# Conditioned attention, then layers of rotary windowed attention and GELU-gated feed-forward

A Trainium2 kernel in raw Bass, and a series of changes to it. Each change is traced through the code, then its result is given.

The five engines run separate programs: `condition()` computes a conditioned attention over tiles of 128 rows, and each of `L` layers then runs `attention(l)` and `feed(l)`. Operands of the large matmuls are split into a high and a low part, and `three_passes` accumulates three products of them in PSUM. In `condition()` a tile of `c_x` is transposed into `bank[0]`, copied as two parts into `c_xT`, projected, transposed again through `bank[1]`, projected by `c_wo` and stored from `out_tiles`. Ordering between engines is by counted semaphores. Pool first adds `START` to every semaphore in `sems` and then raises `started`, and waits on the semaphores in `sems` are written as `START` plus a running count.

## The inputs

The reference program's inputs, by name, type and shape:

~~~text
x: float32 [2, 2048, 512]
cond_1024: float32 [2, 512]
L0_cond_Wq: float32 [512, 512]
L0_cond_bq: float32 [512]
L0_cond_Wk: float32 [512, 512]
L0_cond_bk: float32 [512]
L0_cond_Wv: float32 [512, 512]
L0_cond_bv: float32 [512]
L0_cond_Wo: float32 [512, 512]
L0_cond_bo: float32 [512]
L0_ffn_wqkv: float32 [2, 512, 1536]
L0_ffn_q_scale: float32 [2, 64]
L0_ffn_k_scale: float32 [2, 64]
L0_ffn_wo: float32 [2, 512, 512]
L0_ffn_ln_g: float32 [2, 512]
L0_ffn_ln_b: float32 [2, 512]
L0_ffn_w1: float32 [2, 512, 2730]
L0_ffn_b1: float32 [2, 2730]
L0_ffn_w2: float32 [2, 1365, 512]
L0_ffn_b2: float32 [2, 512]
~~~

## The kernel

This version passes the check below. Parts that the changes do not touch are left out, as marked.

~~~python
from contextlib import ExitStack
import numpy as np
import concourse.bass as bass
from concourse import mybir
F32 = mybir.dt.float32
F32R = mybir.dt.float32r
I32 = mybir.dt.int32
ALU = mybir.AluOpType
ACT = mybir.ActivationFunctionType
AX_X = mybir.AxisListType.X
P = 128
QUAD = 4
RSQRT_SEED = float(0x5F3759DF)
MASKED = -1.0e37
START = 1
def rope_tables(n, dim, window):
    half = np.arange(0, dim, 2, dtype=np.float32)
    inv_freq = (np.float32(1.0) / np.power(np.float32(10000.0), half / np.float32(dim))).astype(np.float32)
    t = np.arange(n, dtype=np.float32)
    freqs = t[:, None] * inv_freq[None, :]
    base = (half + np.float32(0.4 * dim)) / np.float32(1.4 * dim)
    power = (t - np.float32(n // 2)) / np.float32(window // 2)
# ... lines 23 to 34 left out
def adaln_ffn_program(nc, x, cond, wqT, bq, wk, bk, wvT, bv, woT, bo,
                      wqkv, q_scale, k_scale, wo, ln_g, ln_b, w1, b1, w2, b2, out):
    B, N, D = x.shape
    L, _, QKV = wqkv.shape
    HD = q_scale.shape[1]
    INNER = QKV // 3
    H = INNER // HD
    HID = w2.shape[1]
    CH = 16
    CHD = D // CH
    KT_ = D // P
    PAIRS = INNER // P
    TB = N // P
    TILES = B * TB
    BLOCKS = TILES // QUAD
    BPB = TB // QUAD
    HM = -(-HID // P)
    ROWS = [min(P, HID - m * P) for m in range(HM)]
    WIN = 3
    SLOTS = QUAD + WIN - 1
    HALF = D // 2
    BROWS = N + 1
    SROWS = B * BROWS + QUAD * P + 1
    CW = HALF + CH // 2
# ... lines 59 to 66 left out
    x_in = nc.dram_tensor("x_layer_in", (SROWS, D), F32).ap()
    x_mid = nc.dram_tensor("x_after_attention", (SROWS, D), F32).ap()
    x_rows = x.rearrange("b n d -> (b n) d")
    out_rows = out.rearrange("b n d -> (b n) d")
    ctx = ExitStack()
    sems = []
    def sem(name):
        sems.append(ctx.enter_context(nc.semaphore(name)))
        return sems[-1]
    def sb_in(stack):
        return lambda name, shape, dt=F32: stack.enter_context(nc.sbuf_tensor(name, shape, dt))
    def pair(sb, name, shape):
        return sb(name + "_hi", shape, F32R), sb(name + "_lo", shape, F32R)
    with ctx:
        sb = sb_in(ctx)
        ident = sb("ident", [P, P])
        f_last_cell = sb("f_last_cell", [P, 1])
        out_tiles = sb("out_tiles", [P, 2, D])
        bank = [ctx.enter_context(nc.psum_tensor(f"bank{i}", [P, 512], F32)) for i in range(2)]
        pt_banks = ctx.enter_context(nc.psum_tensor("bank23", [P, 2, 512], F32))
        bank += [pt_banks[:, 0, :], pt_banks[:, 1, :]]
        bank += [ctx.enter_context(nc.psum_tensor(f"bank{i}", [P, 512], F32)) for i in range(4, 8)]
# ... lines 89 to 143 left out
            a_P = s("a_P", [P, 4, WIN * P])
            a_PT = pair(s, "a_PT", [P, 2, WIN * P])
        with ExitStack() as st:
            s = sb_in(st)
            f_h = s("f_h", [P, QUAD, D])
            f_res = s("f_res", [P, QUAD, D])
            f_x = s("f_x", [P, 2, D])
            f_stage1 = s("f_stage1", [P, 2, 2, KT_, P])
            f_stage2 = s("f_stage2", [P, 2, D])
            f_b2 = s("f_b2", [P, D])
            f_b1 = s("f_b1", [P, 2, HM])
            f_ln = s("f_ln", [P, 2, KT_])
            f_stats = s("f_stats", [P, QUAD, 6])
            f_mv = s("f_mv", [P, QUAD, 2])
            f_rs = s("f_rs", [P, 3, QUAD])
            f_w1 = pair(s, "f_w1", [P, KT_, 2 * HID])
            f_w2 = pair(s, "f_w2", [P, HM, D])
            f_hraw = s("f_hraw", [P, 2, QUAD * P])
            f_hT = pair(s, "f_hT", [P, 2, KT_, QUAD * P])
            f_gate = s("f_gate", [P, 2, QUAD * P])
            f_uraw = s("f_uraw", [P, 2, QUAD * P])
            f_u = pair(s, "f_u", [P, 2, QUAD * P])
        started = ctx.enter_context(nc.semaphore("started"))
        waits_over = {eng.engine: sem(f"waits_over{i}") for i, eng in enumerate((nc.sync, nc.tensor, nc.vector, nc.gpsimd))}
        ident_in = sem("ident_in"); zero_set = sem("zero_set"); pads_out = sem("pads_out")
        c_q_in = sem("c_q_in"); c_bk_in = sem("c_bk_in"); c_bias_in = sem("c_bias_in"); c_wq_in = sem("c_wq_in"); c_wk_in = sem("c_wk_in")
        c_wv_in = sem("c_wv_in"); c_wo_in = sem("c_wo_in"); c_x_in = [sem(f"c_x_in{i}") for i in range(QUAD)]
        c_bk_set = sem("c_bk_set"); c_q_mm = sem("c_q_mm"); c_q_set = sem("c_q_set"); c_A_mm = sem("c_A_mm")
        c_A_set = sem("c_A_set"); c_wvo_hi = sem("c_wvo_hi"); c_wvo_lo = sem("c_wvo_lo"); c_Ab_hi = sem("c_Ab_hi")
        c_Ab_lo = sem("c_Ab_lo"); c_xT_mm = sem("c_xT_mm"); c_xT_hi = sem("c_xT_hi"); c_xT_lo = sem("c_xT_lo")
        c_v_mm = sem("c_v_mm"); c_att_add = sem("c_att_add"); c_att_set = sem("c_att_set"); c_v_biased = sem("c_v_biased")
        c_ctx_set = sem("c_ctx_set"); c_ctxT_mm = sem("c_ctxT_mm"); c_ctxT_hi = sem("c_ctxT_hi")
        c_ctxT_lo = sem("c_ctxT_lo"); c_o_mm = sem("c_o_mm"); c_o_set = sem("c_o_set")
        c_stored = [sem(f"c_stored{i}") for i in range(2)]
        a_const_in = sem("a_const_in"); a_scale_in = sem("a_scale_in"); a_rope_in = sem("a_rope_in")
        a_stage_in = [sem(f"a_stage_in{i}") for i in range(2)]
        a_w_hi = sem("a_w_hi"); a_w_lo = sem("a_w_lo"); a_rope_set = sem("a_rope_set"); a_carry_zero = sem("a_carry_zero")
        a_h_in = [sem(f"a_h_in{i}") for i in range(QUAD)]; a_res_in = [sem(f"a_res_in{i}") for i in range(2)]
        a_hT_mm = sem("a_hT_mm"); a_hT_hi = sem("a_hT_hi"); a_hT_lo = sem("a_hT_lo")
        a_q_mm = sem("a_q_mm"); a_k_mm = sem("a_k_mm"); a_v_mm = sem("a_v_mm")
        a_q_copied = sem("a_q_copied"); a_q_squared = sem("a_q_squared")
        a_k_copied = sem("a_k_copied"); a_k_squared = sem("a_k_squared"); a_ss_set = sem("a_ss_set")
        a_rs_step = sem("a_rs_step"); a_norms_set = sem("a_norms_set")
        a_krot_step = sem("a_krot_step"); a_k_rotated = sem("a_k_rotated"); a_k_normed = sem("a_k_normed")
        a_qrot_step = sem("a_qrot_step"); a_q_rotated = sem("a_q_rotated")
# ... lines 189 to 207 left out
        STEPS = range(-3, TILES + 1)
        W_ORDER = (1, 0, 2, 3)
        SPLIT_BY_ACT = 3
        FHTS = (BLOCKS + 1) * KT_
        def row_of(block, tile):
            return (block * QUAD + tile) * P + block // BPB
        def row_of_tile(x):
            return x * P + x // TB
        def here(x):
            return 0 <= x < TILES
        def load_shifted(sp, src, dst, row, done):
            sp.dma_start(dst[:, 0:HALF], src[bass.ds(row + 1, P), 0:HALF]).then_inc(done, 16)
            sp.dma_start(dst[:, HALF:D], src[bass.ds(row, P), HALF:D]).then_inc(done, 16)
# ... lines 221 to 235 left out
        SLOT = {0: 0, 1: 1, 2: 2, 3: 3, 4: 4, 5: 5, T01: 6, 6: 7, T23: 8, 7: 9, 8: 10, 9: 11, 10: 12}
        assert HM == 11 and BLOCKS % 2 == 0
        def pair_of(u, what):
            return 4 + 2 * ((SLOT[what] + u * len(SLOT)) % 2)
        def waits_end(eng):
            eng.sem_inc(waits_over[eng.engine], 1)
        def three_passes(pe, dst, w, m, start, stop):
            pe.matmul(dst, w[0], m[0], start=start, stop=False)
            pe.matmul(dst, w[0], m[1], start=False, stop=False)
            return pe.matmul(dst, w[1], m[0], start=False, stop=stop)
        ctx.enter_context(nc.allow_non_contiguous_dma(reason="small vectors laid along the partitions"))
        block = ctx.enter_context(nc.Block())
        @block.sync
        def _(sp):
            def condition():
                for k in range(KT_):
                    sp.dma_start(c_wq[:, k, :], wqT[k * P:(k + 1) * P, :]).then_inc(c_wq_in, 16)
                    if k == 0:
                        sp.dma_start(c_cond[:], cond).then_inc(c_q_in, 16)
                sp.dma_start(ident[:], ident_dram).then_inc(ident_in, 16)
                sp.dma_start(c_x[:, 0, :], x_rows[0:P, :]).then_inc(c_x_in[0], 16)
                sp.dma_start(c_bq[:], bq.rearrange("(k p) -> p k", p=P)).then_inc(c_q_in, 16)
                sp.dma_start(c_headmask[:], headmask_dram.rearrange("p (k h) -> p k h", k=KT_)).then_inc(c_q_in, 16)
                sp.dma_start(c_wv_raw[:], wvT.rearrange("(k p) n -> p k n", p=P)).then_inc(c_wv_in, 16)
                for r in range(1, QUAD):
                    sp.dma_start(c_x[:, r, :], x_rows[r * P:(r + 1) * P, :]).then_inc(c_x_in[r], 16)
                sp.dma_start(c_bv[:], bv.unsqueeze(0).to_broadcast([P, D])).then_inc(c_bias_in, 16)
                sp.dma_start(c_bo[:], bo.unsqueeze(0).to_broadcast([P, D])).then_inc(c_bias_in, 16)
                sp.wait_ge(zero_set, START + 1)
                for scratch in (x_in, x_mid):
                    for b in range(B):
                        sp.dma_start(scratch[b * BROWS:b * BROWS + 1, :], zero[0:1, :]).then_inc(pads_out, 16)
                    for r in range(QUAD):
                        sp.dma_start(scratch[B * BROWS + r * P:B * BROWS + (r + 1) * P, :], zero[:]).then_inc(pads_out, 16)
                    sp.dma_start(scratch[SROWS - 1:SROWS, :], zero[0:1, :]).then_inc(pads_out, 16)
                sp.wait_ge(started, 1)
                for b in range(B):
                    for blk in range(0, BPB):
                        tile0 = (b * BPB + blk) * QUAD
                        for j in range(QUAD):
                            sp.wait_ge(c_o_set, START + tile0 + j + 1)
                            sp.dma_start(x_in[bass.ds(b * BROWS + 1 + (blk * QUAD + j) * P, P), :],
                                         out_tiles[:, j % 2, :]).then_inc(c_stored[j % 2], 16)
                            nxt = (b * BPB + blk + 1) if b + 1 < B else (b * BPB) + (blk + 1) % BPB
                            sp.wait_ge(c_xT_mm, START + tile0 + j + 1)
                            sp.dma_start(c_x[:, j, :], x_rows[bass.ds((nxt * QUAD + j) * P, P), :])\
                              .then_inc(c_x_in[j], 16)
                for i in range(2):
                    sp.wait_ge(c_stored[i], START + TILES // 2 * 16)
                for j in range(QUAD):
                    sp.wait_ge(c_x_in[j], START + (BLOCKS + 1) * 16)
                sp.wait_ge(pads_out, START + 16 * 2 * (B + QUAD + 1))
            def attention(l):
                for i in range(QUAD):
                    sp.wait_ge(f_stored[i], START + l * (BLOCKS * 32))
                    waits_end(sp)
                sp.wait_ge(f_hT_lo, START + l * FHTS)
                sp.wait_ge(f_hT_hi, START + l * FHTS)
# ... lines 294 to 357 left out
            def feed(l):
# ... lines 359 to 367 left out
                waits_end(sp)
                sp.sem_inc(a_over, 1)
                for w, v in ((0, ln_g), (1, ln_b)):
                    sp.dma_start(f_ln[:, w, :], v[bass.ds(l, 1), :].rearrange("a (k p) -> p (a k)", p=P)).then_inc(f_small_in, 16)
# ... lines 372 to 383 left out
                            sp.dma_start(f_b1[:, side, 0:HM - 1],
                                         b1[bass.ds(l, 1), c0:c0 + (HM - 1) * P].rearrange("a (m p) -> p (a m)", p=P))\
                              .then_inc(f_small_in, 16)
                            sp.dma_start(f_b1[0:ROWS[-1], side, HM - 1:HM],
                                         b1[bass.ds(l, 1), c0 + (HM - 1) * P:c0 + HID].rearrange("a p -> p a"))\
                              .then_inc(f_small_in, 16)
                        sp.dma_start(f_b2[:], b2[bass.ds(l, 1), :].to_broadcast([P, D])).then_inc(f_small_in, 16)
                for blk in range(0, BLOCKS):
                    n = l * BLOCKS + blk
                    for j in range(QUAD):
                        sp.wait_ge(f_stored[j], START + n * 32)
                        sp.dma_start(f_res[:, j, :], x_mid[bass.ds(row_of(blk, j) + 1, P), :])\
                          .then_inc(f_res_in[j], 16)
                    for j in range(QUAD):
                        sp.wait_ge(f_res_step, START + 2 * (n * QUAD + j - 2 + 1) if j >= 2 else START + 2 * n * QUAD)
                        sp.dma_start(f_x[:, j % 2, :], x_rows[bass.ds((blk * QUAD + j) * P, P), :])\
                          .then_inc(f_x_in[j % 2], 16)
                    for j in range(QUAD):
                        sp.wait_ge(f_out_set, START + n * QUAD + j + 1)
                        sp.dma_start(x_in[bass.ds(row_of(blk, j) + 1, P), :], f_res[:, j, :]).then_inc(f_stored[j], 16)
                        sp.dma_start(out_rows[bass.ds((blk * QUAD + j) * P, P), :], f_res[:, j, :])\
                          .then_inc(f_stored[j], 16)
            condition()
            for l in range(0, L):
                attention(l)
                feed(l)
            for i in range(QUAD):
                sp.wait_ge(f_stored[i], START + L * (BLOCKS * 32))
            sp.wait_ge(f_h_in, START + L * (BLOCKS + 1) * 32)
        @block.tensor
        def _(pe):
            def transpose_tile(dst, src):
                for k in range(KT_):
                    mm = pe.transpose(dst[:, k * P:(k + 1) * P], src[:, k * P:(k + 1) * P], ident[:])
                return mm
            def condition():
                pe.wait_ge(c_q_in, START + 3 * 16)
                pe.wait_ge(c_wq_in, START + KT_ * 16)
                for m in range(KT_):
                    for k in range(KT_):
                        mm = pe.matmul(bank[6][:, m * B:(m + 1) * B], c_wq[:, k, m * P:(m + 1) * P], c_cond[:, k, :],
                                       start=(k == 0), stop=(k == KT_ - 1))
                mm.then_inc(c_q_mm, 1)
                pe.wait_ge(ident_in, START + 16)
                pe.wait_ge(c_x_in[0], START + 16)
                transpose_tile(bank[0], c_x[:, 0, :]).then_inc(c_xT_mm, 1)
                pe.wait_ge(c_q_set, START + 2)
                pe.wait_ge(c_wk_in, START + 16)
                for k in range(KT_):
                    for m in range(KT_):
                        mm = pe.matmul(bank[1][:, k * B * CH:(k + 1) * B * CH], c_wk[:, m, k * P:(k + 1) * P],
                                       c_qblk[:, m, :, :].rearrange("p b h -> p (b h)"),
                                       start=(m == 0), stop=(m == KT_ - 1))
                pe.wait_ge(c_bk_set, START + 1)
                for m in range(KT_):
                    mm = pe.matmul(bank[2][:, 0:B * CH], c_bk_wide[:, m, :],
                                   c_qblk[:, m, :, :].rearrange("p b h -> p (b h)"),
                                   start=(m == 0), stop=(m == KT_ - 1))
                mm.then_inc(c_A_mm, 1)
                pe.wait_ge(started, 1)
                for b in range(B):
                    for blk in range(0, BPB):
                        t0 = (b * BPB + blk) * QUAD
                        n0 = b * BPB + blk
                        def x_T(j):
                            pe.wait_ge(c_x_in[j], START + (n0 + 1) * 16)
                            pe.wait_ge(c_xT_lo, START + t0 + j)
                            pe.wait_ge(c_xT_hi, START + t0 + j)
                            transpose_tile(bank[0], c_x[:, j, :]).then_inc(c_xT_mm, 1)
                        def v(j):
                            pe.wait_ge(c_xT_hi, START + t0 + j + 1)
                            pe.wait_ge(c_xT_lo, START + t0 + j + 1)
                            if j < 2:
                                pe.wait_ge(c_ctx_set, START + 2 * t0)
                            else:
                                pe.wait_ge(c_ctx_set, START + 2 * (t0 + j - 1))
                            for half in range(2):
                                for k in range(KT_):
                                    mm = three_passes(pe, bank[2 + 2 * (j % 2) + half][:, 0:CW],
                                                      [c_xT[i][:, j % 2, k, :] for i in range(2)],
                                                      [c_wv[i][:, k, half, :] for i in range(2)],
                                                      k == 0, k == KT_ - 1)
                                mm.then_inc(c_v_mm, 1)
                        def ctx_T(j):
                            pe.wait_ge(c_ctx_set, START + 2 * (t0 + j + 1))
                            pe.wait_ge(c_ctxT_lo, START + t0 + j)
                            pe.wait_ge(c_ctxT_hi, START + t0 + j)
                            transpose_tile(bank[1], c_ctx[:, j % 2, :]).then_inc(c_ctxT_mm, 1)
                        def o(j):
                            pe.wait_ge(c_ctxT_hi, START + t0 + j + 1)
                            pe.wait_ge(c_ctxT_lo, START + t0 + j + 1)
                            pe.wait_ge(c_wvo_hi, START + 2)
                            pe.wait_ge(c_wvo_lo, START + 2)
                            if j < 2:
                                pe.wait_ge(c_o_set, START + t0)
                            else:
                                pe.wait_ge(c_o_set, START + t0 + j - 1)
                            for k in range(KT_):
                                mm = three_passes(pe, bank[6 + j % 2][:],
                                                  [c_ctxT[i][:, j % 2, k, :] for i in range(2)],
                                                  [c_wo[i][:, k, :] for i in range(2)], k == 0, k == KT_ - 1)
                            mm.then_inc(c_o_mm, 1)
                        if t0 > 0:
                            x_T(0)
                        pe.wait_ge(c_Ab_hi, START + b + 1)
                        pe.wait_ge(c_Ab_lo, START + b + 1)
                        pe.wait_ge(c_wvo_hi, START + 1)
                        pe.wait_ge(c_wvo_lo, START + 1)
                        x_T(1)
                        v(0)
                        x_T(2)
                        v(1)
                        ctx_T(0)
                        x_T(3)
                        v(2)
                        ctx_T(1)
                        o(0)
                        v(3)
                        ctx_T(2)
                        o(1)
                        ctx_T(3)
                        o(2)
                        o(3)
            def attention(l):
                G = l * TILES
                turn, work = bank[6], bank[7]
                def h_T(x):
                    pe.wait_ge(a_h_in[x % QUAD], START + (l * BLOCKS + x // QUAD + 1) * 32)
                    if x == 1:
                        pe.wait_ge(a_hT_lo, START + G + 1)
# ... lines 514 to 645 left out
                def one_block(blk, u):
                    n = l * BLOCKS + blk
                    nh = l * FHTS + (blk + 1) * KT_
                    def up(m):
                        if m == 0:
                            pe.wait_ge(f_hT_hi, START + nh)
                            pe.wait_ge(f_hT_lo, START + nh)
                        if m >= 2:
                            pe.wait_ge(f_u_raw, START + n * HM + (m if m in (6, 7) else m - 1))
                        if m == 8:
                            pe.wait_ge(f_hT_raw, START + nh + KT_)
                        for which, dst, done in ((0, pair_of(u, m), f_a_mm), (1, pair_of(u, m) + 1, f_g_mm)):
                            pe.wait_ge(f_w1_hi, START + l * HM + m + 1)
                            pe.wait_ge(f_w1_lo, START + l * HM + m + 1)
                            c0 = which * HID + m * P
                            for k in range(KT_):
                                mm = three_passes(pe, bank[dst][0:ROWS[m], :],
                                                  [f_w1[i][:, k, c0:c0 + ROWS[m]] for i in range(2)],
                                                  [f_hT[i][:, u, k, :] for i in range(2)], k == 0, k == KT_ - 1)
                            mm.then_inc(done, 1)
                    def next_h_T(k):
                        if k == 0:
                            pe.wait_ge(f_h_normed, START + (l * (BLOCKS + 1) + blk + 2) * QUAD)
                            pe.wait_ge(f_u_raw, START + n * HM + 5)
                        else:
                            pe.wait_ge(f_hT_raw, START + nh + 2)
                        h_T(k, bank[pair_of(u, T01 if k == 0 else T23)])
                        h_T(k + 1, bank[pair_of(u, T01 if k == 0 else T23) + 1])
                    def down(m):
                        pe.wait_ge(f_u_hi, START + n * HM + m + 1)
                        pe.wait_ge(f_u_lo, START + n * HM + m + 1)
                        pe.wait_ge(f_w2_hi, START + l * HM + m + 1)
                        pe.wait_ge(f_w2_lo, START + l * HM + m + 1)
                        for j in range(QUAD):
                            if m == 0:
                                pe.wait_ge(f_out_set, START + n * QUAD)
                            mm = three_passes(pe, bank[j][:],
                                              [f_u[i][0:ROWS[m], m % 2, j * P:(j + 1) * P] for i in range(2)],
                                              [f_w2[i][0:ROWS[m], m, :] for i in range(2)], m == 0, m == HM - 1)
                        mm.then_inc(f_w2_mm, 1)
                    for m in range(HM):
                        up(m)
                        if 1 <= m < HM - 1:
                            down(m - 1)
                        if m == 5:
                            next_h_T(0)
                        if m == 6:
                            next_h_T(2)
                    down(HM - 2)
                    down(HM - 1)
                for two in range(0, BLOCKS // 2):
                    one_block(two * 2, 0)
                    one_block(two * 2 + 1, 1)
            condition()
            for l in range(0, L):
                attention(l)
                feed(l)
        @block.scalar
        def _(act):
            def condition():
                act.dma_start(c_wk[:], wk.rearrange("(k p) n -> p k n", p=P)).then_inc(c_wk_in, 16)
                act.dma_start(c_bk[:], bk.rearrange("(k p) -> p k", p=P)).then_inc(c_bk_in, 16)
                act.dma_start(c_wo_raw[:], woT.rearrange("(k p) n -> p k n", p=P)).then_inc(c_wo_in, 16)
                act.wait_ge(started, 1)
                act.wait_ge(c_xT_mm, START + 1)
                act.activation(c_xT[0][:, 0, :, :], bank[0][:].rearrange("p (k n) -> p k n", k=KT_),
                               ACT.Copy).then_inc(c_xT_hi, 1)
                for n, (raw_in, parts) in enumerate(((c_wv_in, None), (c_wo_in, None))):
                    act.wait_ge(raw_in, START + 16)
                    if n == 0:
                        for half in range(2):
                            cp = act.activation(c_wv[0][:, :, half, 0:HALF],
                                                c_wv_raw[:, :, half * HALF:(half + 1) * HALF], ACT.Copy)
                    else:
                        cp = act.activation(c_wo[0][:], c_wo_raw[:], ACT.Copy)
                    cp.then_inc(c_wvo_hi, 1)
                for b in range(B):
                    act.wait_ge(c_A_set, START + 1)
                    if b > 0:
                        act.wait_ge(c_v_mm, START + 2 * b * TB)
                    for half in range(2):
                        cp = act.activation(c_wv[0][:, :, half, HALF:CW],
                                            c_A[:, :, b * CH + half * (CH // 2):b * CH + (half + 1) * (CH // 2)], ACT.Copy)
                    cp.then_inc(c_Ab_hi, 1)
                    for blk in range(0, BPB):
                        t0 = (b * BPB + blk) * QUAD
                        def x_T(j):
                            act.wait_ge(c_xT_mm, START + t0 + j + 1)
                            act.wait_ge(c_v_mm, START + (2 * (t0 if j < 2 else t0 + j - 1)))
                            act.activation(c_xT[0][:, j % 2, :, :], bank[0][:].rearrange("p (k n) -> p k n", k=KT_),
                                           ACT.Copy).then_inc(c_xT_hi, 1)
                        def ctx_T(j):
                            act.wait_ge(c_ctxT_mm, START + t0 + j + 1)
                            act.wait_ge(c_o_mm, START + (t0 if j < 2 else t0 + j - 1))
                            act.activation(c_ctxT[0][:, j % 2, :, :], bank[1][:].rearrange("p (k n) -> p k n", k=KT_),
                                           ACT.Copy).then_inc(c_ctxT_hi, 1)
                        if t0 > 0:
                            x_T(0)
                        x_T(1)
                        x_T(2)
                        ctx_T(0)
                        x_T(3)
                        ctx_T(1)
                        ctx_T(2)
                        ctx_T(3)
            def attention(l):
                G = l * TILES
# ... lines 753 to 758 left out
                def q_copy(x):
                    act.wait_ge(a_q_rotated, START + G + x)
                    act.activation(a_qraw[:], work[:], ACT.Copy).then_inc(a_q_copied, 1)
# ... lines 762 to 860 left out
                def one_block(blk, u):
                    n = l * BLOCKS + blk
                    act.wait_ge(f_hT_mm, START + l * FHTS + blk * KT_ + KT_)
                    load_shifted_block(act, x_mid, f_h, row_of(blk + 1, 0), f_h_in)
                    def h_T(k):
                        act.wait_ge(f_hT_raw, START + l * FHTS + (blk + 1) * KT_ + k + 1)
                        if k == 0:
                            act.wait_ge(f_g_mm, START + n * HM)
                        act.activation(f_hT[0][:, 1 - u, k, :], f_hraw[:, k % 2, :], ACT.Copy).then_inc(f_hT_hi, 1)
                    for m in range(HM):
                        act.wait_ge(f_g_mm, START + n * HM + m + 1)
                        act.wait_ge(f_u_raw, START + (n * HM + m - 1 if m >= 2 else n * HM))
                        act.activation(f_gate[0:ROWS[m], m % 2, :], bank[pair_of(u, m) + 1][0:ROWS[m], :], ACT.Gelu,
                                       bias=f_b1[0:ROWS[m], 1, m:m + 1]).then_inc(f_gelu, 1)
                        act.wait_ge(f_u_raw, START + n * HM + m + 1)
                        act.wait_ge(f_w2_mm, START + (n * HM + m - 1 if m >= 2 else n * HM))
                        act.activation(f_u[0][0:ROWS[m], m % 2, :], f_uraw[0:ROWS[m], m % 2, :], ACT.Copy)\
                           .then_inc(f_u_hi, 1)
                        if m == 5:
                            h_T(0)
                            h_T(1)
                        if m == 6:
                            h_T(2)
                            h_T(3)
                for two in range(0, BLOCKS // 2):
                    one_block(two * 2, 0)
                    one_block(two * 2 + 1, 1)
            condition()
            for l in range(0, L):
                attention(l)
                feed(l)
        @block.vector
        def _(dve):
            def condition():
                dve.memset(zero[:], 0.0).then_inc(zero_set, 1)
                dve.memset(f_last_cell[:], -1.0).then_inc(f_last_set, 1)
                dve.wait_ge(started, 1)
                dve.wait_ge(c_q_in, START + 3 * 16)
                dve.wait_ge(c_q_mm, START + 1)
                dve.tensor_tensor(c_qT[:], bank[6][:, 0:KT_ * B].rearrange("p (k b) -> p k b", k=KT_),
                                  c_bq[:].unsqueeze(2).to_broadcast([P, KT_, B]), ALU.add).then_inc(c_q_set, 1)
                dve.wait_ge(c_q_set, START + 1)
                dve.tensor_tensor(c_qblk[:], c_headmask[:].unsqueeze(2).to_broadcast([P, KT_, B, CH]),
                                  c_qT[:].unsqueeze(3).to_broadcast([P, KT_, B, CH]), ALU.mult).then_inc(c_q_set, 1)
                dve.wait_ge(c_bk_in, START + 16)
                dve.tensor_copy(c_bk_wide[:], c_bk[:].unsqueeze(2).to_broadcast([P, KT_, P])).then_inc(c_bk_set, 1)
                dve.wait_ge(c_xT_hi, START + 1)
                dve.tensor_tensor(c_xT[1][:, 0, :, :], bank[0][:].rearrange("p (k n) -> p k n", k=KT_),
                                  c_xT[0][:, 0, :, :], ALU.subtract).then_inc(c_xT_lo, 1)
                dve.wait_ge(c_wvo_hi, START + 1)
                for half in range(2):
                    lo = dve.tensor_tensor(c_wv[1][:, :, half, 0:HALF], c_wv_raw[:, :, half * HALF:(half + 1) * HALF],
                                           c_wv[0][:, :, half, 0:HALF], ALU.subtract)
                lo.then_inc(c_wvo_lo, 1)
                dve.wait_ge(c_A_mm, START + 1)
                dve.tensor_copy(c_A[:], bank[1][:, 0:KT_ * B * CH].rearrange("p (k n) -> p k n", k=KT_))
                dve.tensor_copy(c_c[:], bank[2][:, 0:B * CH]).then_inc(c_A_set, 1)
                dve.wait_ge(c_A_set, START + 1)
                for b in range(B):
# ... lines 920 to 925 left out
                    if b == 0:
                        dve.wait_ge(c_wvo_hi, START + 2)
                        dve.tensor_tensor(c_wo[1][:], c_wo_raw[:], c_wo[0][:], ALU.subtract).then_inc(c_wvo_lo, 1)
                        dve.wait_ge(c_bias_in, START + 2 * 16)
                    for blk in range(0, BPB):
                        t0 = (b * BPB + blk) * QUAD
                        def x_T(j):
                            dve.wait_ge(c_xT_hi, START + t0 + j + 1)
                            dve.tensor_tensor(c_xT[1][:, j % 2, :, :], bank[0][:].rearrange("p (k n) -> p k n", k=KT_),
                                              c_xT[0][:, j % 2, :, :], ALU.subtract).then_inc(c_xT_lo, 1)
# ... lines 936 to 962 left out
                        def o(j):
                            dve.wait_ge(c_o_mm, START + t0 + j + 1)
                            dve.wait_ge(c_stored[j % 2], START + (t0 // 2 + j // 2) * 16)
                            dve.tensor_tensor(out_tiles[:, j % 2, :], bank[6 + j % 2][:], c_bo[:], ALU.add).then_inc(c_o_set, 1)
                        if t0 > 0:
                            x_T(0)
                        x_T(1)
                        context(0)
                        x_T(2)
                        context(1)
                        ctx_T(0)
                        x_T(3)
                        context(2)
                        ctx_T(1)
# ... lines 977 to 983 left out
            def attention(l):
                G = l * TILES
# ... lines 986 to 1093 left out
            def feed(l):
                LN = 15 + 2 * QUAD
# ... lines 1096 to 1201 left out
        def _(pool):
            def attention(l):
                G = l * TILES
                RS = 14
                halves = lambda a: a.rearrange("p (h t d) -> p h t d", h=H, t=2)
                table = lambda x, c: a_rope[:, x % TB:x % TB + 1, c, :].rearrange("p a (t d) -> p a t d", t=2)\
                    .to_broadcast([P, H, 2, HD // 2])
                def step(k, base, ins):
                    ins.then_inc(a_rs_step, 1)
                    pool.wait_ge(a_rs_step, START + base + k + 1)
                def norms(x):
                    base = (G + x) * RS
                    pool.wait_ge(a_ss_set, START + 2 * (G + x + 1))
                    pool.wait_ge(a_k_normed, START + G + x)
                    if x >= 2:
                        pool.wait_ge(a_S_masked, START + (G + x - 1) * H)
                    waits_end(pool)
                    step(0, base, pool.tensor_scalar(a_ss[:], a_ss[:], 1e-24, None, ALU.max))
                    waits_end(pool)
                    step(1, base, pool.tensor_scalar(a_rs[:].bitcast(I32), a_ss[:].bitcast(I32), -0.5, RSQRT_SEED,
                                                     ALU.mult, ALU.add))
                    for i in range(3):
                        step(2 + 4 * i, base, pool.tensor_tensor(a_rt[:], a_rs[:], a_rs[:], ALU.mult))
                        step(3 + 4 * i, base, pool.tensor_tensor(a_rt[:], a_rt[:], a_ss[:], ALU.mult))
                        waits_end(pool)
                        step(4 + 4 * i, base, pool.tensor_scalar(a_rt[:], a_rt[:], -0.5, 1.5, ALU.mult, ALU.add))
                        step(5 + 4 * i, base, pool.tensor_tensor(a_rs[:], a_rs[:], a_rt[:], ALU.mult))
                    waits_end(pool)
                    pool.tensor_scalar(a_q8[:, x % 2, :], a_rs[:, 0:H], -8.0, None, ALU.mult).then_inc(a_norms_set, 1)
                def rotate_q(x):
                    pool.wait_ge(a_q_copied, START + G + x + 1)
                    pool.wait_ge(a_k_rotated, START + G + x + 1)
                    pool.wait_ge(a_QT_mm, START + G + x)
                    pool.tensor_tensor(halves(a_tmp[:]), halves(a_qraw[:])[:, :, ::-1, :], table(x, 1), ALU.mult)\
                        .then_inc(a_qrot_step, 1)
                    pool.tensor_tensor(halves(a_qrot[:]), halves(a_qraw[:]), table(x, 0), ALU.mult).then_inc(a_qrot_step, 1)
                    pool.wait_ge(a_qrot_step, START + 2 * (G + x) + 2)
                    pool.tensor_tensor(a_qrot[:], a_qrot[:], a_tmp[:], ALU.add).then_inc(a_q_rotated, 1)
                def rotate_k(x):
                    pool.wait_ge(a_k_copied, START + G + x + 1)
                    pool.wait_ge(a_q_rotated, START + G + x)
                    pool.wait_ge(a_KT_mm, START + G + x)
                    pool.tensor_tensor(halves(a_tmp[:]), halves(a_kraw[:])[:, :, ::-1, :], table(x, 3), ALU.mult)\
                        .then_inc(a_krot_step, 1)
                    pool.tensor_tensor(halves(a_krot[:]), halves(a_kraw[:]), table(x, 2), ALU.mult).then_inc(a_krot_step, 1)
                    pool.wait_ge(a_krot_step, START + 2 * (G + x) + 2)
                    pool.tensor_tensor(a_krot[:], a_krot[:], a_tmp[:], ALU.add).then_inc(a_k_rotated, 1)
                pool.wait_ge(a_scale_in, START + (l + 1) * (6 * 16))
                pool.wait_ge(a_rope_in, START + (l + 1) * 16)
                pool.tensor_tensor(a_rope[:], a_rope[:], a_qk_scale[:].unsqueeze(1).to_broadcast([P, TB, 4, HD]), ALU.mult)\
                    .then_inc(a_rope_set, 1)
                for part in range(2):
                    pool.memset(a_KT[part][:].bitcast(F32)[:, :, 0:2 * P], 0.0).then_inc(a_carry_zero, 1)
                    pool.memset(a_V[part][:].bitcast(F32)[:, 0:2, :], 0.0).then_inc(a_carry_zero, 1)
                pool.wait_ge(a_rope_set, START + l + 1)
                for t in STEPS:
                    if here(t + 1):
                        rotate_q(t + 1)
                        norms(t + 1)
                    if here(t + 2):
                        rotate_k(t + 2)
            def feed(l):
                for m in range(HM):
                    pool.wait_ge(f_stage1_in[m % 2], START + (l * ((HM + 1 - m % 2) // 2) + m // 2 + 1) * 32)
                    waits_end(pool)
                    wide = lambda part: f_w1[part][:, :, :].rearrange("p k (s n) -> p s k n", s=2)[:, :, :, m * P:m * P + ROWS[m]]
                    raw = f_stage1[:, m % 2, :, :, 0:ROWS[m]]
                    if m >= SPLIT_BY_ACT:
                        for side in range(2):
                            pool.tensor_copy(wide(0)[:, side], raw[:, side]).then_inc(f_w1_step, 1)
                    pool.wait_ge(f_w1_step, START + (l * HM + m + 1) * 2)
                    for side in range(2):
                        lo = pool.tensor_tensor(wide(1)[:, side], raw[:, side], wide(0)[:, side], ALU.subtract)
                        if side == 0:
                            lo.then_inc(f_w1_hi, 1)
                        else:
                            lo.then_inc(f_w1_lo, 1)
                    pool.wait_ge(f_stage2_in[m % 2], START + (l * ((HM + 1 - m % 2) // 2) + m // 2 + 1) * 16)
                    if m >= SPLIT_BY_ACT:
                        waits_end(pool)
                        pool.tensor_copy(f_w2[0][0:ROWS[m], m, :], f_stage2[0:ROWS[m], m % 2, :]).then_inc(f_w2_hi, 1)
                    pool.wait_ge(f_w2_hi, START + l * HM + m + 1)
                    pool.tensor_tensor(f_w2[1][0:ROWS[m], m, :], f_stage2[0:ROWS[m], m % 2, :], f_w2[0][0:ROWS[m], m, :],
                                       ALU.subtract).then_inc(f_w2_lo, 1)
            for s in sems:
                pool.sem_inc(s, START)
            pool.sem_inc(started, 1)
            for l in range(0, L):
                attention(l)
                feed(l)
_INS = ["x", "cond_1024", "L0_cond_Wq", "L0_cond_bq", "L0_cond_Wk", "L0_cond_bk", "L0_cond_Wv", "L0_cond_bv",
        "L0_cond_Wo", "L0_cond_bo", "L0_ffn_wqkv", "L0_ffn_q_scale", "L0_ffn_k_scale", "L0_ffn_wo", "L0_ffn_ln_g",
        "L0_ffn_ln_b", "L0_ffn_w1", "L0_ffn_b1", "L0_ffn_w2", "L0_ffn_b2"]
_TRANSPOSED = ("L0_cond_Wq", "L0_cond_Wv", "L0_cond_Wo")
def kernel(**inputs):
    import concourse.bacc as bacc
    from concourse.bass_utils import run_bass_kernel_spmd
    nc = bacc.Bacc("TRN2", target_bir_lowering=False, num_devices=1, dynamic_dma_scratch_size=2048)
    arrays, args = {}, []
    for name in _INS:
        a = np.asarray(inputs[name])
        if name == "cond_1024":
            a = a.reshape(a.shape[0], -1, P).transpose(2, 1, 0)
        a = np.ascontiguousarray(a.T if name in _TRANSPOSED else a)
        arrays[f"in_{name}"] = a
        args.append(nc.dram_tensor(f"in_{name}", a.shape, mybir.dt.from_np(a.dtype), kind="ExternalInput").ap())
    shape = tuple(np.asarray(inputs["x"]).shape)
    args.append(nc.dram_tensor("out", shape, F32, kind="ExternalOutput").ap())
    adaln_ffn_program(nc, *args)
# ... lines 1311 to 1313 left out
~~~

## The check

Each version is built for the chip and then run in the instruction-level simulator with its race detector on. The run must end, and the outputs must be finite and agree with the reference within bounds. A version can fail by a data race (a PSUM bank conflict among them), a semaphore race, a deadlock, NaN or inf, wrong values, a read of memory that it has not written, or a refusal by the build. The simulator fills memory that was never written with NaN and refuses most reads of bytes that still belong to an earlier tile.

## Change 1, to the kernel above

~~~diff
--- before.py
+++ after.py
@@ -163,7 +163,6 @@
             f_gate = s("f_gate", [P, 2, QUAD * P])
             f_uraw = s("f_uraw", [P, 2, QUAD * P])
             f_u = pair(s, "f_u", [P, 2, QUAD * P])
-        started = ctx.enter_context(nc.semaphore("started"))
         waits_over = {eng.engine: sem(f"waits_over{i}") for i, eng in enumerate((nc.sync, nc.tensor, nc.vector, nc.gpsimd))}
         ident_in = sem("ident_in"); zero_set = sem("zero_set"); pads_out = sem("pads_out")
         c_q_in = sem("c_q_in"); c_bk_in = sem("c_bk_in"); c_bias_in = sem("c_bias_in"); c_wq_in = sem("c_wq_in"); c_wk_in = sem("c_wk_in")
@@ -268,7 +267,6 @@
                     for r in range(QUAD):
                         sp.dma_start(scratch[B * BROWS + r * P:B * BROWS + (r + 1) * P, :], zero[:]).then_inc(pads_out, 16)
                     sp.dma_start(scratch[SROWS - 1:SROWS, :], zero[0:1, :]).then_inc(pads_out, 16)
-                sp.wait_ge(started, 1)
                 for b in range(B):
                     for blk in range(0, BPB):
                         tile0 = (b * BPB + blk) * QUAD
@@ -440,7 +438,6 @@
                                    c_qblk[:, m, :, :].rearrange("p b h -> p (b h)"),
                                    start=(m == 0), stop=(m == KT_ - 1))
                 mm.then_inc(c_A_mm, 1)
-                pe.wait_ge(started, 1)
                 for b in range(B):
                     for blk in range(0, BPB):
                         t0 = (b * BPB + blk) * QUAD
@@ -706,7 +703,6 @@
                 act.dma_start(c_wk[:], wk.rearrange("(k p) n -> p k n", p=P)).then_inc(c_wk_in, 16)
                 act.dma_start(c_bk[:], bk.rearrange("(k p) -> p k", p=P)).then_inc(c_bk_in, 16)
                 act.dma_start(c_wo_raw[:], woT.rearrange("(k p) n -> p k n", p=P)).then_inc(c_wo_in, 16)
-                act.wait_ge(started, 1)
                 act.wait_ge(c_xT_mm, START + 1)
                 act.activation(c_xT[0][:, 0, :, :], bank[0][:].rearrange("p (k n) -> p k n", k=KT_),
                                ACT.Copy).then_inc(c_xT_hi, 1)
@@ -894,7 +890,6 @@
             def condition():
                 dve.memset(zero[:], 0.0).then_inc(zero_set, 1)
                 dve.memset(f_last_cell[:], -1.0).then_inc(f_last_set, 1)
-                dve.wait_ge(started, 1)
                 dve.wait_ge(c_q_in, START + 3 * 16)
                 dve.wait_ge(c_q_mm, START + 1)
                 dve.tensor_tensor(c_qT[:], bank[6][:, 0:KT_ * B].rearrange("p (k b) -> p k b", k=KT_),
@@ -1285,7 +1280,6 @@
                                        ALU.subtract).then_inc(f_w2_lo, 1)
             for s in sems:
                 pool.sem_inc(s, START)
-            pool.sem_inc(started, 1)
             for l in range(0, L):
                 attention(l)
                 feed(l)
~~~

The change deletes the `started` semaphore, its increment in the pool program, and the waits on it in the `condition()` functions of the other four engines. Two things are to be checked: whether every wait counted from `START` keeps its meaning while `pool.sem_inc(s, START)` may be pending, and whether every access to `bank[0]`, `c_xT` and `out_tiles` once behind `started` is ordered by its own waits.

`for s in sems:` with `pool.sem_inc(s, START)` heads the pool program and no wait precedes it, so the extra count always arrives. While it is pending, a wait at `START + n` on a semaphore raised by ones asks for n + 1 real increments, so it passes no earlier. On the load semaphores of `condition()` the threshold is everything issued so far plus one: `c_q_in` needs 49 where three loads give 48, and `c_x_in[0]` needs 17, its reload being held back by `c_xT_mm`. Such a wait stays shut until Pool's count lands. Pool counts in the order of `sems`: `v(0)` first waits for `c_ctx_set` at `START` and `o(0)` for `c_o_set` at `START`, neither of which VectorE has raised yet, and the first stands later in the list than `c_v_mm`, the second later than `c_o_mm`. Pool's counts on `c_v_mm` and `c_o_mm` are therefore in before the tensor engine raises them.

For `bank[0]`, ScalarE waits for `c_xT_mm` at `START + 1`, two counts. The first transpose gives one. The next comes from `x_T(1)`, which needs `c_xT_hi` and `c_xT_lo` at `START + 1`, raised by the copies of tile 0 themselves. `bank[0]` and `c_xT` stay in order.

For `out_tiles`, the store follows `c_o_set` at `START + tile0 + j + 1`. VectorE rewrites a slot only after `c_stored[j % 2]` holds 16 counts for every earlier store.

Verdict: it passes the check.

Result: the version passed the check.

## Change 2, on top of change 1

~~~diff
--- before.py
+++ after.py
@@ -416,7 +416,8 @@
                 return mm
             def condition():
                 pe.wait_ge(c_q_in, START + 3 * 16)
-                pe.wait_ge(c_wq_in, START + KT_ * 16)
+                for k in range(KT_):
+                    pe.wait_ge(c_wq_in, START + (k + 1) * 16)
                 for m in range(KT_):
                     for k in range(KT_):
                         mm = pe.matmul(bank[6][:, m * B:(m + 1) * B], c_wq[:, k, m * P:(m + 1) * P], c_cond[:, k, :],
~~~

The change replaces the tensor engine's single wait on `c_wq_in` for all `KT_` loads with a run of waits, one per 16 counts, ahead of the same matmuls. Two things are to be checked: whether the last wait still covers every slice of `c_wq` that the matmuls read, and whether each intermediate count of `c_wq_in` is well defined with several loads in flight on that semaphore.

`out_tiles` has `D` columns and takes a whole 512-column bank, so `KT_ = D // P` is 4. Four loads fill `c_wq`, each adding 16 to `c_wq_in`, and Pool adds `START`. The last wait in the run asks for `START + 64`, which is that whole total, and it stands before the first matmul. Every slice that the matmuls read has landed by then.

The waits ahead of it ask for `START + 16`, `START + 32` and `START + 48`. The sync engine issues the four loads with no wait between them, all on one semaphore, and Pool's `sem_inc` is not ordered against them. The Trainium skill, "DMA: Bandwidth & Descriptors", states that a DMA's 16 counts come from engines finishing independently, and that DMAs in flight on one semaphore mix their counts.

So `START + 16` can be met by one load's counts and Pool's, or by the loads' counts alone while Pool's is pending. Which increment meets the wait is undefined: a semaphore race. A chip would not be harmed, because the full count still precedes every matmul.

Verdict: it fails with a semaphore race.

Result: the version failed with a semaphore race.

~~~text
SemaphoreRace: PE (I-1499) waits for semaphore $110 c_wq_in >= 17, which can be met by Pool (I-39964) (incremented it to 17) and also by SP (I-56) (incremented it to 65): on hardware the wait may pass after either.
~~~

## Change 3, on top of change 1

~~~diff
--- before.py
+++ after.py
@@ -432,7 +432,6 @@
                         mm = pe.matmul(bank[1][:, k * B * CH:(k + 1) * B * CH], c_wk[:, m, k * P:(k + 1) * P],
                                        c_qblk[:, m, :, :].rearrange("p b h -> p (b h)"),
                                        start=(m == 0), stop=(m == KT_ - 1))
-                pe.wait_ge(c_bk_set, START + 1)
                 for m in range(KT_):
                     mm = pe.matmul(bank[2][:, 0:B * CH], c_bk_wide[:, m, :],
                                    c_qblk[:, m, :, :].rearrange("p b h -> p (b h)"),
@@ -469,8 +468,6 @@
                         def o(j):
                             pe.wait_ge(c_ctxT_hi, START + t0 + j + 1)
                             pe.wait_ge(c_ctxT_lo, START + t0 + j + 1)
-                            pe.wait_ge(c_wvo_hi, START + 2)
-                            pe.wait_ge(c_wvo_lo, START + 2)
                             if j < 2:
                                 pe.wait_ge(c_o_set, START + t0)
                             else:
~~~

The change removes the tensor engine's wait on `c_bk_set` before the `bank[2]` matmuls and its waits on `c_wvo_hi` and `c_wvo_lo` at `START + 2` in `o(j)`. Two things are to be checked: whether the waits on `c_ctxT_hi` and `c_ctxT_lo` imply that both parts of `c_wo` are written, and whether an earlier wait orders the write of `c_bk_wide` before those matmuls.

ScalarE writes `c_wo[0]` ahead of its batch loop. VectorE writes `c_wo[1]` in the `if b == 0:` block, after `c_wvo_hi` at `START + 2` and before its loop's first `x_T(1)`. The tensor engine runs `x_T(2)` before `o(0)`, and that waits for `c_xT_lo` at `START + 2`: the subtract of tile 0, VectorE's `x_T(1)` and Pool's count. VectorE's queue is strict FIFO, so both parts of `c_wo` are written before the `c_ctxT_hi` and `c_ctxT_lo` waits are reached.

`c_bk_wide` is written by VectorE's `dve.tensor_copy(c_bk_wide[:], ...)`, which follows the writes of `c_qT` and `c_qblk`, waits for the `c_bk_in` load and raises `c_bk_set`. Ahead of the `bank[2]` matmuls the tensor engine's nearest waits are `c_q_set` at `START + 2` and `c_wk_in` at `START + 16`. The first is complete with the `c_qblk` write, one instruction before the copy. The second is a load of another tensor.

The tensor engine can therefore finish its `bank[1]` matmuls and read `c_bk_wide[:, 0, :]` while the copy still waits for `c_bk_in`. Write and read are unordered: a data race.

Verdict: it fails with a data race.

Result: the version failed with a data race.

~~~text
RaceCondition: Single-core race (core 0)
READ(c_bk_wide) without proper synchronization with prior op WRITE(c_bk_wide) which is DVE instruction #5, but this READ is only synchronized with DVE instructions through #4.
Prior Instruction I-31807 : DVE TensorCopy wait:S[c_bk_in]>=17 out=[dt.float32@c_bk_wide_set:[[512, 128], [1, 512]]] in=[dt.float32@c_bk_set:[[4, 128], [1, 4], [0, 128]]]  update:S[c_bk_set]++1
Current Instruction I-1538 :  PE Matmult out=[dt.float32@bank23_set:[[1024, 128], [1, 32]]] in=[dt.float32@c_qblk_set:[[128, 128], [1, 32]], dt.float32@c_bk_wide_set:[[512, 128], [1, 128]]] start_tensor_calc=True stop_tensor_calc=False tile_size=(128, 128) tile_position=(0, 0) 
~~~

## Change 4, to the kernel above

~~~diff
--- before.py
+++ after.py
@@ -440,7 +440,6 @@
                                    c_qblk[:, m, :, :].rearrange("p b h -> p (b h)"),
                                    start=(m == 0), stop=(m == KT_ - 1))
                 mm.then_inc(c_A_mm, 1)
-                pe.wait_ge(started, 1)
                 for b in range(B):
                     for blk in range(0, BPB):
                         t0 = (b * BPB + blk) * QUAD
@@ -472,8 +471,6 @@
                         def o(j):
                             pe.wait_ge(c_ctxT_hi, START + t0 + j + 1)
                             pe.wait_ge(c_ctxT_lo, START + t0 + j + 1)
-                            pe.wait_ge(c_wvo_hi, START + 2)
-                            pe.wait_ge(c_wvo_lo, START + 2)
                             if j < 2:
                                 pe.wait_ge(c_o_set, START + t0)
                             else:
~~~

The change removes the tensor engine's wait on `started` and, in `o(j)`, its waits on `c_wvo_hi` and `c_wvo_lo` at `START + 2`. Two things are to be checked: whether the tile loop's waits, such as those on `c_xT_lo` and `c_o_set`, keep their meaning without `started`, and whether the waits on `c_ctxT_hi` and `c_ctxT_lo` imply that both parts of `c_wo` are written.

`c_xT_lo` and `c_o_set` are raised only by VectorE, behind its own `dve.wait_ge(started, 1)`, and Pool raises `started` after adding `START` everywhere. Pool's count is therefore always under VectorE's. `x_T(1)` asks for `c_xT_lo` at `START + 1`, the subtract of tile 0. `o(0)` and `o(1)` first ask for `c_o_set` at `START`, Pool's count alone, and `bank[6]` is free because the `c_qT` read was awaited through `c_q_set`. `o(2)` asks for `START + 1`, VectorE's read of tile 0 from `bank[6]`.

ScalarE writes `c_wo[0]` before its batch loop, and its `ctx_T` raises `c_ctxT_hi` only inside. VectorE waits for `c_wvo_hi` at `START + 2`, both ScalarE splits, then writes `c_wo[1]`, then enters its tile loop.

The Trainium skill, "PSUM — Partial Sum Buffer", states that ScalarE and VectorE queues are strict FIFO. The tensor engine runs `x_T(2)` before `o(0)`, and its `c_xT_lo` wait at `START + 2` covers VectorE's in-loop `x_T(1)`, which follows the `c_wo[1]` write. Both parts are written when `o(0)` starts.

Verdict: it passes the check.

Result: the version passed the check.

## Change 5, to the kernel above

~~~diff
--- before.py
+++ after.py
@@ -483,12 +483,11 @@
                                                   [c_ctxT[i][:, j % 2, k, :] for i in range(2)],
                                                   [c_wo[i][:, k, :] for i in range(2)], k == 0, k == KT_ - 1)
                             mm.then_inc(c_o_mm, 1)
-                        if t0 > 0:
-                            x_T(0)
+                        x_T(0)
                         pe.wait_ge(c_Ab_hi, START + b + 1)
                         pe.wait_ge(c_Ab_lo, START + b + 1)
-                        pe.wait_ge(c_wvo_hi, START + 1)
-                        pe.wait_ge(c_wvo_lo, START + 1)
+                        pe.wait_ge(c_wvo_hi, START + 2)
+                        pe.wait_ge(c_wvo_lo, START + 2)
                         x_T(1)
                         v(0)
                         x_T(2)
@@ -696,6 +695,7 @@
                 for two in range(0, BLOCKS // 2):
                     one_block(two * 2, 0)
                     one_block(two * 2 + 1, 1)
+            pe.wait_ge(started, 1)
             condition()
             for l in range(0, L):
                 attention(l)
~~~

The change makes the tensor engine's `x_T(0)` unconditional, raises its `c_wvo_hi` and `c_wvo_lo` waits to `START + 2`, and adds a `started` wait before `condition()`. Two things are to be checked: whether both semaphores can reach `START + 2` before `x_T(1)` and `v(0)` run, and whether each count of `c_xT_mm` matches the tile that its readers take from `bank[0]`.

ScalarE raises `c_wvo_hi` twice ahead of its batch loop. VectorE raises `c_wvo_lo` once before its loop and once in the `if b == 0:` block, ahead of its in-loop `x_T` calls. With Pool's count each reaches `START + 2`, and no printed wait on the way needs a count from `x_T(1)` or `v(0)`.

The first transpose in `condition()` puts tile 0 in `bank[0]`. ScalarE then waits for `c_xT_mm` at `START + 1` and reads the whole bank. The unconditional `x_T(0)` at `t0 = 0` rewrites that bank on the same 128 partitions. Its waits on `c_xT_lo` and `c_xT_hi` ask for `START + 0`, which Pool's count alone meets, and the earlier `c_q_set` and `c_bk_set` waits cover VectorE work that precedes VectorE's own `c_xT_hi` wait. Nothing orders the write after ScalarE's read. The Trainium skill, "PSUM — Partial Sum Buffer", makes two engines in one bank and quadrant at once a collision.

The repeat also puts `c_xT_mm` one ahead, so ScalarE's `x_T(1)`, waiting at `START + 2`, can take tile 0 again. The bank write comes first, since the last transpose of that same call adds the surplus count.

Verdict: it fails with a data race.

Result: the version failed with a data race.

~~~text
PsumBankConflict: PSUM bank conflict (core 0): PE WRITE(bank0) and the earlier Activation READ(bank0) both use PSUM bank 0, partitions 0-31, and nothing orders them: the earlier instruction is Activation instruction #4 and engine PE is only synchronized with Activation instructions through #0. Two engines may not access one 2048-byte PSUM bank within the same 32-partition quadrant at the same time, reads included and whether or not their bytes overlap (here partitions 0-127 on Activation and 0-127 on PE): the bank is one single-ported RAM per partition and the hardware does not arbitrate. On trn2 the NEFF runs to completion and NRT reports TRAINIUM_NC_ERROR_TYPE_PSUM_COLLISION (NRT_EXEC_COMPLETED_WITH_ERR, code 1004), a colliding read can return corrupted data and a colliding Activation or DVE write is mostly dropped; measured for every pairing of a PE write, an Activation read or write and a DVE read or write in one block, clean across quadrants and across banks. Order the two with a semaphore wait, or put them on different banks. (neuron-cc's scheduler fences such pairs, in a pass concourse does not run; Tile serializes the accesses to each PSUM bank.)
[cut]
~~~

## Change 6, to the kernel above

~~~diff
--- before.py
+++ after.py
@@ -268,7 +268,6 @@
                     for r in range(QUAD):
                         sp.dma_start(scratch[B * BROWS + r * P:B * BROWS + (r + 1) * P, :], zero[:]).then_inc(pads_out, 16)
                     sp.dma_start(scratch[SROWS - 1:SROWS, :], zero[0:1, :]).then_inc(pads_out, 16)
-                sp.wait_ge(started, 1)
                 for b in range(B):
                     for blk in range(0, BPB):
                         tile0 = (b * BPB + blk) * QUAD
@@ -403,6 +402,7 @@
                         sp.dma_start(x_in[bass.ds(row_of(blk, j) + 1, P), :], f_res[:, j, :]).then_inc(f_stored[j], 16)
                         sp.dma_start(out_rows[bass.ds((blk * QUAD + j) * P, P), :], f_res[:, j, :])\
                           .then_inc(f_stored[j], 16)
+            sp.wait_ge(started, 1)
             condition()
             for l in range(0, L):
                 attention(l)
~~~

The change moves the sync engine's wait on `started` from the middle of `condition()` to just before the call to it, ahead of its first loads. Two things are to be checked: whether the pool program reaches its increment of `started` without needing anything the sync engine issues later, and whether the stores from `out_tiles` and reloads of `c_x` stay ordered by `c_o_set` and `c_xT_mm`.

Pool's program defines `attention` and `feed`, then runs `for s in sems:` with `pool.sem_inc(s, START)` and `pool.sem_inc(started, 1)`. No wait and no load stands before those lines; Pool's first wait is inside `attention(l)`. The sync engine's early wait on `started` therefore needs nothing that the sync engine issues, and its loads follow once Pool has counted. Engines waiting on `c_wq_in` or `c_q_in` only wait longer.

With `started` passed, `c_o_set` and `c_xT_mm` already hold Pool's one. VectorE raises `c_o_set` with each add into `out_tiles[:, j % 2, :]`, so `START + tile0 + j + 1` means that tile `tile0 + j` is written before its store. VectorE rewrites the slot only after `c_stored[j % 2]` reaches 16 per earlier store.

`c_xT_mm` rises once per tile, on the last of its `KT_` transposes; matmuls complete in program order, so that count covers all of them. The reload of `c_x[:, j, :]` waits for `START + tile0 + j + 1`, after the tensor engine has read the old rows, and `x_T` waits for 16 further counts on `c_x_in[j]`.

Verdict: it passes the check.

Result: the version passed the check.
